# A change to a kernel

A Trainium2 kernel in raw Bass. Each change is traced through the code before it is run; then its result is given, and at the end why.

## The inputs

From the reference program:

~~~python
kernel_name = 'mk_sandwich_d4_jaxref_r4_fef1c5'
~~~

The reference program's inputs, by name, type and shape:

~~~text
L0_attn_x: float32 [8, 512, 256]
L0_attn_norm1_w: float32 [256]
L0_attn_norm2_w: float32 [256]
L0_attn_conv_w: float32 [256, 4]
L0_attn_conv_b: float32 [256]
L0_attn_wq: float32 [256, 256]
L0_attn_wk: float32 [256, 256]
L0_attn_wv: float32 [256, 256]
L0_attn_wb: float32 [256, 16]
L0_attn_wa: float32 [256, 16]
L0_attn_wo: float32 [256, 256]
L0_attn_wg: float32 [256, 691]
L0_attn_wu: float32 [256, 691]
L0_attn_wd: float32 [691, 256]
L0_ffn_router_w: float32 [256, 16]
L0_ffn_wg_r: float32 [16, 256, 64]
L0_ffn_wu_r: float32 [16, 256, 64]
L0_ffn_wd_r: float32 [16, 64, 256]
L0_ffn_wg_s: float32 [2, 256, 128]
L0_ffn_wu_s: float32 [2, 256, 128]
L0_ffn_wd_s: float32 [2, 128, 256]
L1_attn_fw_in_w: float32 [1024, 256]
L1_attn_fw_conv_w: float32 [512, 1, 4]
L1_attn_fw_conv_b: float32 [512]
L1_attn_fw_xproj_w: float32 [48, 512]
L1_attn_fw_dt_w: float32 [512, 16]
L1_attn_fw_dt_b: float32 [512]
L1_attn_fw_Alog: float32 [512, 16]
L1_attn_fw_Dp: float32 [512]
L1_attn_fw_out_w: float32 [256, 512]
L1_attn_bw_in_w: float32 [1024, 256]
L1_attn_bw_conv_w: float32 [512, 1, 4]
L1_attn_bw_conv_b: float32 [512]
L1_attn_bw_xproj_w: float32 [48, 512]
L1_attn_bw_dt_w: float32 [512, 16]
L1_attn_bw_dt_b: float32 [512]
L1_attn_bw_Alog: float32 [512, 16]
L1_attn_bw_Dp: float32 [512]
L1_attn_bw_out_w: float32 [256, 512]
L1_attn_proj_w: float32 [256, 512]
L1_attn_proj_b: float32 [256]
L1_attn_ln_w: float32 [256]
L1_attn_ln_b: float32 [256]
L1_ffn_router_w: float32 [8, 256]
L1_ffn_w1: float32 [8, 512, 256]
L1_ffn_w2: float32 [8, 256, 512]
L2_attn_W_hash: float32 [256, 16]
L2_attn_W_q: float32 [256, 256]
L2_attn_b_q: float32 [256]
L2_attn_W_v: float32 [256, 256]
L2_attn_b_v: float32 [256]
L2_attn_W_o: float32 [256, 256]
L2_attn_b_o: float32 [256]
L2_ffn_CB: float32 [256, 256]
L2_ffn_SCB: float32 [256]
L2_ffn_bias: float32 [256]
L3_attn_w_attn: float32 [256, 768]
L3_attn_w_proj: float32 [256, 256]
L3_attn_decay_raw: float32 [16]
L3_ffn_w_freq_real: float32 [256, 256]
L3_ffn_w_freq_imag: float32 [256, 256]
L3_ffn_bias: float32 [256]
~~~

## The kernel

This version passes the check below. Parts that the changes do not touch are left out, as marked.

~~~python
from contextlib import ExitStack
import numpy as np
import concourse.bass as bass
from concourse import mybir
F32 = mybir.dt.float32
BF16 = mybir.dt.bfloat16
I32 = mybir.dt.int32
U32 = mybir.dt.uint32
ALU = mybir.AluOpType
ACT = mybir.ActivationFunctionType
AX = mybir.AxisListType
P = 128
# ... lines 13 to 21 left out
    def mark(self, ins):
        self.n += 1
        return ins.then_inc(self.sem, 1)
# ... lines 25 to 27 left out
    def link(self, ins):
        self.mark(ins)
        self.wait()
# ... lines 31 to 34 left out
class Signals:
    def __init__(self, nc, ctx, layer):
        self.nc, self.ctx, self.layer, self.taken = nc, ctx, layer, []
    def __call__(self, name):
        self.taken.append(self.ctx.enter_context(self.nc.semaphore(f"{self.layer}_{name}")))
# ... lines 40 to 49 left out
class Core:
    def __init__(self, nc, ctx):
        self.nc = nc
        sb = lambda name, shape, dt=F32: ctx.enter_context(nc.sbuf_tensor(name, shape, dt))
        self.X = sb("X", [P, NT, DIM])
# ... lines 55 to 59 left out
        self.tmp = sb("tmp", [P, TPB, DIM])
# ... lines 61 to 69 left out
    chain.mark(dve.scalar_tensor_tensor(out=y, in0=t, scalar=1.5, in1=y, op0=ALU.subtract, op1=ALU.mult))
# ... lines 71 to 78 left out
def norm_stage(dve, chain, core, tiles, stage, eps=LN_EPS):
    if stage == 0:
        for j, tile in enumerate(tiles):
            chain.mark(dve.bn_stats(core.stats[:, j, :], tile))
    elif stage == 1:
# ... lines 84 to 94 left out
def front_stage(dve, chain, core, b, xn, xn_ready, stage):
    tiles = [core.X[:, TPB * b + j, :] for j in range(TPB)]
# ... lines 97 to 106 left out
def back_stage(dve, chain, core, b, y, stage, y_read=None):
# ... lines 108 to 111 left out
    for j in range(TPB):
        last = dve.tensor_scalar(core.tmp[:, j, :], y[:, j, :], core.mv[:, j, 0:1], core.rs[:, 0, j:j + 1],
# ... lines 114 to 120 left out
    xb = core.X[:, bass.ds(TPB * b, TPB), :]
    chain.mark(dve.tensor_tensor(xb, xb, core.tmp[:, :, :], ALU.add))
def back(dve, chain, core, b, y, y_read=None):
# ... lines 124 to 132 left out
def prologue(core, ctx, x_dram):
    nc = core.nc
    core.first_loaded, core.x_loaded = (ctx.enter_context(nc.semaphore(n)) for n in ("first_loaded", "x_loaded"))
    blank = ctx.enter_context(nc.semaphore("ident_steps"))
    with nc.Block() as block:
        @block.sync
        def _(sp):
            for rows, tiles, done in ((slice(0, 1), slice(0, TPB), core.first_loaded), (slice(1, BATCH), slice(TPB, NT), core.x_loaded)):
                sp.dma_start(core.X[:, tiles, :], x_dram[rows].rearrange("b (j p) d -> p (b j) d", p=P)).then_inc(done, 16)
# ... lines 142 to 150 left out
def store_row(sp, core, out_dram, b, stored):
    sp.dma_start(out_dram[b].rearrange("(j p) d -> p j d", p=P), core.X[:, TPB * b:TPB * (b + 1), :]).then_inc(stored, 16)
def epilogue(core, out_dram, rows=range(BATCH)):
# ... lines 154 to 160 left out
def delta_project(core, qkv, gates, conv_w_dram, conv_b_dram, norm_w_dram, w_dram):
    nc = core.nc
    name = "proj"
    K = conv_w_dram.shape[1]
    HEADS, HD = 16, 16
    QK = 2 * DIM
    with ExitStack() as ctx:
        sb = lambda n, shape, dt=F32: ctx.enter_context(nc.sbuf_tensor(f"{name}_{n}", shape, dt))
        ps = lambda n, shape: ctx.enter_context(nc.psum_tensor(f"{name}_{n}", shape, F32))
# ... lines 170 to 176 left out
        sq = sb("sq", [P, TPB, 2 * HD, HEADS])
        norm = sb("norm", [P, 5, TPB * QK // HD])
# ... lines 179 to 188 left out
        def _(sp):
            sp.dma_start(cw[:, :, :], conv_w_dram.rearrange("(k p) n -> p k n", p=P)).then_inc(loaded, 16)
            with nc.allow_non_contiguous_dma(reason="two short vectors"):
# ... lines 192 to 195 left out
        def _(pe):
# ... lines 197 to 200 left out
            def row(b, last=False, more=True):
                pe.wait_ge(xc_ready, b + 1)
                for j in range(TPB):
                    wait_from(pe, tile_read, 3 * (TPB * b + j - 1))
                    for half, (lo, hi) in enumerate(((0, QK), (QK, 3 * DIM + 2 * HEADS))):
# ... lines 206 to 215 left out
        def _(act):
# ... lines 217 to 224 left out
            def row(b, last=False, more=True):
# ... lines 226 to 230 left out
                for j in range(TPB):
                    act.wait_ge(tile_ready, TPB * b + j + 1)
                    heads = bass.ds(HEADS * b, HEADS)
                    for c in range(3):
                        src = pq[:, j % 2, c // 2, c % 2 * DIM:c % 2 * DIM + DIM].rearrange("p (h e) -> p e h", e=HD)
                        act.activation(qkv[:, j, c * HD:(c + 1) * HD, heads], src, ACT.Copy).then_inc(qk_ready if c == 1 else tile_read, 1)
# ... lines 237 to 246 left out
        def _(pool):
# ... lines 248 to 250 left out
            def row(b):
                pool.wait_ge(qk_ready, TPB * (b + 1))
                wait_from(pool, qk_done, b)
                own = qkv[:, :, 0:2 * HD, bass.ds(HEADS * b, HEADS)]
# ... lines 255 to 259 left out
        def _(dve):
            chain = Chain(dve, chain_dve)
            def front_rms(b):
                tiles = [core.X[:, TPB * b + j, :] for j in range(TPB)]
# ... lines 264 to 291 left out
            def lengths(b):
                dve.wait_ge(sq_ready, b + 1)
                chain.link(dve.tensor_reduce(norm[:, 1, :].rearrange("p (g h) -> p g h", h=HEADS), sq[:, :, :, :].rearrange("p j (c e) h -> p (j c) h e", e=HD), AX.X, ALU.add))
                chain.link(dve.tensor_scalar(norm[:, 2, :], norm[:, 1, :], 1e-6, None, ALU.add))
                rsqrt(dve, chain, norm[:, 0, :], norm[:, 2, :], norm[:, 3, :], norm[:, 4, :])
                for c in range(2):
                    part = qkv[:, :, c * HD:(c + 1) * HD, bass.ds(HEADS * b, HEADS)]
                    scale = norm[:, 0, :].rearrange("p (j c h) -> p j c h", j=TPB, c=2)[:, :, c, :]
                    last = dve.tensor_tensor(part, part, scale.unsqueeze(2).broadcast_to([P, TPB, HD, HEADS]), ALU.mult)
# ... lines 301 to 311 left out
            dve.wait_ge(loaded, 16 * 4)
            convolve(0)
            dve.wait_ge(turned, 1)
            dve.wait_ge(core.x_loaded, 16)
            front_rms(1)
            chain.restart()
            rows_but_two(dve, row)
def rows_but_two(eng, row):
    row(0)
    with eng.Fori(1, BATCH - 2) as b:
        row(b)
    row(BATCH - 2, more=False)
    row(BATCH - 1, last=True, more=False)
def delta_recurrence(core, qkv, gates):
    nc = core.nc
    name = "scan"
    HEADS, HD = 16, 16
    SPANS = SEQ // P
    HP = P // 2
    PARTS = 2 * SPANS
    DIMS = 8
    GROUPS = 3 * HD // DIMS
    G = 4
    TURNS = HP // G
    HALF = HD // 2
    AT_CONVERT, AT_SCALE, AT_OUT = 4, 11, 12
    with ExitStack() as ctx:
        sb = lambda n, shape, dt=F32: ctx.enter_context(nc.sbuf_tensor(f"{name}_{n}", shape, dt))
        ps = lambda n, shape: ctx.enter_context(nc.psum_tensor(f"{name}_{n}", shape, F32))
        sem = Signals(nc, ctx, name)
# ... lines 342 to 348 stand in the diff
        states = ps("states", [P, 2 * G, HD, HD])
        d_bank = ps("d", [P, SEQ])
        d = d_bank[:, 0:2 * HD].rearrange("p (a v) -> p a v", a=2)
        pk = ps("pk", [P, 2, DIMS, HP])
        po = ps("po", [P, 4, P])
        names = "sent taken filled scaled states_ready copied states_used o_sent o_taken chain_dve chain_pool".split()
        sent, taken, filled, scaled, states_ready, copied, states_used, o_sent, o_taken, chain_dve, chain_pool = (sem(n) for n in names)
        block = sem.block()
        PER = GROUPS + 1
        @block.tensor
        def _(pe):
            def convert(h):
                s, own = h // 2, slice(h % 2 * HP, (h % 2 + 1) * HP)
                for g in range(PER):
                    n = PER * h + g
                    wait_from(pe, taken, n - 1)
                    for i in range(DIMS if g < GROUPS else 2):
                        src = qkv[own, s, g * DIMS + i, :] if g < GROUPS else gates[own, s, i, :]
                        last = pe.transpose(pk[:, n % 2, i, :], src, core.ident[own, own])
                    last.then_inc(sent, 1)
            def turn_out(s):
                for g in range(HD // 4):
                    pe.wait_ge(states_used, 2 * TURNS * (s + 1))
                    wait_from(pe, o_taken, 4 * s + g)
                    for i in range(4):
                        last = pe.transpose(po[:, i, :], o[:, s % 2, :, 4 * g + i], core.ident[:, :])
                    last.then_inc(o_sent, 1)
            convert(0)
            for h in range(PARTS):
                if h + 1 < PARTS:
# ... lines 379 to 383 left out
        def _(act):
            def convert(h, g):
                n = PER * h + g
                if g == 0:
                    wait_from(act, states_used, TURNS * (h - 1))
                act.wait_ge(sent, n + 1)
                if g < GROUPS:
                    part, at = (1, 0, 2)[g // 2], g % 2 * DIMS
                    act.activation(kqv[:, h % 2, :, part, at:at + DIMS].rearrange("p t i -> p i t"), pk[:, n % 2, :, :],
                                   ACT.Copy).then_inc(taken, 1)
                else:
                    act.activation(ba[:, h % 2, 0:2, :], pk[:, n % 2, 0:2, :], ACT.Copy)
                    act.activation(ba[:, h % 2, 2, :], pk[:, n % 2, 0, :], ACT.Copy, scale=-1.0).then_inc(taken, 1)
            def fill(h, g):
                n = TURNS * h + g
                if g == 0:
                    act.wait_ge(scaled, h + 1)
                wait_from(act, states_ready, n - 1)
                act.activation(prod[:, n % 2 * G:(n % 2 + 1) * G, :, HD], kqv[:, h % 2, g * G:(g + 1) * G, 2, :], ACT.Copy).then_inc(filled, 1)
            def copy_states(n):
                own = slice(n % 2 * G, (n % 2 + 1) * G)
                act.wait_ge(states_ready, n + 1)
                wait_from(act, states_used, n - 1)
                act.activation(seen[:, own, :, :], states[:, own, :, :], ACT.Copy).then_inc(copied, 1)
            def take_out(s, g):
                act.wait_ge(o_sent, 4 * s + g + 1)
                act.activation(qkv[:, s, 4 * g:4 * g + 4, :], po[:, :, :], ACT.Copy).then_inc(o_taken, 1)
            for g in range(PER):
                convert(0, g)
            for h in range(PARTS):
                for g in range(TURNS):
                    fill(h, g)
                    if h + g > 0:
                        copy_states(TURNS * h + g - 1)
                    if AT_CONVERT <= g < AT_CONVERT + PER and h + 1 < PARTS:
                        convert(h + 1, g - AT_CONVERT)
                    if h >= 2 and h % 2 == 0 and AT_OUT <= g < AT_OUT + 4:
                        take_out(h // 2 - 1, g - AT_OUT)
            copy_states(TURNS * PARTS - 1)
            for g in range(4):
                take_out(SPANS - 1, g)
        @block.gpsimd
        def _(pool):
            chain = Chain(pool, chain_pool)
            def scale(h):
# ... lines 429 to 438 stand in the diff
                if h % 2 == 0 and g == 0:
                    wait_from(pool, o_sent, 4 * (h // 2 - 1))
                tokens = slice(g * G, (g + 1) * G)
                chain.link(pool.tensor_tensor(times_q[:, :, :, :], seen[:, n % 2 * G:(n % 2 + 1) * G, :, :],
                                              kqv[:, h % 2, tokens, 1, :].unsqueeze(2).broadcast_to([P, G, HD, HD]), ALU.mult))
                width = HD // 2
                while width > 1:
                    chain.link(pool.tensor_tensor(times_q[:, :, :, 0:width], times_q[:, :, :, 0:width],
                                                  times_q[:, :, :, width:2 * width], ALU.add))
                    width //= 2
                at = h % 2 * HP + g * G
                pool.tensor_tensor(o[:, h // 2 % 2, at:at + G, :], times_q[:, :, :, 0], times_q[:, :, :, 1], ALU.add).then_inc(states_used, 1)
                pool.wait_ge(states_used, n + 1)
            scale(0)
            for h in range(PARTS):
                for g in range(TURNS):
                    outputs(h, g)
                    if g == AT_SCALE and h + 1 < PARTS:
                        scale(h + 1)
        @block.vector
        def _(dve):
# ... lines 460 to 466 stand in the diff
                        dve.wait_ge(scaled, 2 * s + part + 1)
                    if t % G == 0:
# ... lines 469 to 502 stand in the diff
            with dve.Fori(1, SPANS) as s:
                span(s)
            dve.memset(d[:, 0, :], 0.0).then_inc(states_ready, 1)
def delta_finish(core, o, wo_dram, norm_w_dram, wg_dram, wu_dram, wd_dram):
    nc = core.nc
    AT_OUTPUTS, AT_MIX, AT_NORMALISED = 0, 1, 4
    name = "fin"
    HEADS, HD = 16, 16
    I = wg_dram.shape[1]
    NB = -(-I // P)
    sizes = [min(P, I - P * m) for m in range(NB)]
    with ExitStack() as ctx:
        sb = lambda n, shape, dt=F32: ctx.enter_context(nc.sbuf_tensor(f"{name}_{n}", shape, dt))
        ps = lambda n, shape: ctx.enter_context(nc.psum_tensor(f"{name}_{n}", shape, F32))
        sem = Signals(nc, ctx, name)
        xn = sb("xn", [P, TPB, DIM])
        os = sb("os", [P, TPB, DIM])
        oT = sb("oT", [P, KC, SEQ])
        h, hn = sb("h", [P, 2, TPB, DIM]), sb("hn", [P, TPB, DIM])
        hnT = sb("hnT", [P, 2, KC, SEQ])
        y = sb("y", [P, TPB, DIM])
        act_g, mid = sb("act_g", [P, 2, SEQ]), sb("mid", [P, 2, SEQ])
        wo, wg, wu = sb("wo", [P, KC, DIM]), sb("wg", [P, KC, I]), sb("wu", [P, KC, I])
        wd, nw = sb("wd", [P, NB, DIM]), sb("nw", [P, KC])
        sq = sb("sq", [P, TPB])
        pt = ps("pt", [P, KC, SEQ])
        pgu = ps("pgu", [P, 2, 2, SEQ])
        py = ps("py", [P, TPB, DIM])
        loaded = sem("loaded")
        os_ready, o_sent, oT_ready, mix_ready, hn_ready, hn_sent, hnT_ready = (
# ... lines 533 to 547 left out
        def _(pool):
            def row(b):
                wait_from(pool, o_sent, b)
                pool.tensor_copy(os[:, :, :].rearrange("p j (h e) -> p j h e", e=HD),
# ... lines 552 to 556 left out
        def _(pe):
# ... lines 558 to 571 left out
            def row(b, p, first=False, last=False, more=True):
                def up(m):
# ... lines 574 to 576 left out
                    for i, w in enumerate((wg, wu)):
# ... lines 578 to 631 left out
        def _(dve):
            chain = Chain(dve, chain_dve)
            def residual(b):
                tiles = [core.X[:, TPB * b + j, :] for j in range(TPB)]
# ... lines 636 to 640 left out
            def normalise(b, p, part):
# ... lines 642 to 649 left out
                elif part == 1:
# ... lines 651 to 698 left out
def fused_moe_layer(core, router_dram, wg_dram, wu_dram, wd_dram, spread_dram):
    nc = core.nc
    E = router_dram.shape[1]
    NB = wg_dram.shape[1] // P
    ROWS = spread_dram.shape[0]
    AT_TURN, AT_LOGITS, AT_WEIGHTS = 3, 5, 7
    name = "moe0"
    with ExitStack() as ctx:
        sb = lambda n, shape, dt=F32: ctx.enter_context(nc.sbuf_tensor(f"{name}_{n}", shape, dt))
        ps = lambda n, shape: ctx.enter_context(nc.psum_tensor(f"{name}_{n}", shape, F32))
# ... lines 709 to 714 left out
        spread = sb("spread", [ROWS, NB, P])
# ... lines 716 to 719 left out
        at = sb("at", [P, TPB, 8], U32)
# ... lines 721 to 730 left out
        py = ps("py", [P, TPB, DIM])
# ... lines 732 to 739 left out
        def _(sp):
            sp.dma_start(wr[:, :, :], router_dram.rearrange("(k p) n -> p k n", p=P)).then_inc(router_loaded, 16)
            sp.dma_start(spread[:, :, :], spread_dram).then_inc(loaded, 16)
# ... lines 743 to 753 left out
        def _(pe):
# ... lines 755 to 775 left out
            def row(b, p, first=False, last=False, more=True):
                def up(m):
# ... lines 778 to 780 left out
                    for i, w in enumerate((wg, wu)):
# ... lines 782 to 786 left out
                    pe.matmul(pr[:, :], spread[:, m, :], combT[:, p, :], start=True, stop=True).then_inc(gu_ready, 1)
# ... lines 788 to 846 left out
        def _(dve):
# ... lines 848 to 851 left out
            def shift(b):
                dve.wait_ge(logits_ready, b + 1)
                pl = spare[:, 0:TPB * E].rearrange("p (j e) -> p j e", e=E)
                chain.link(dve.tensor_reduce(total[:, 0, :], pl, AX.X, ALU.max))
                dve.tensor_tensor(logit[:, :, :], pl, total[:, 0, :].unsqueeze(2).broadcast_to([P, TPB, E]),
                                  ALU.subtract).then_inc(shifted, 1)
            def weigh(b):
                dve.wait_ge(exps_ready, b + 1)
                chain.mark(dve.tensor_reduce(total[:, 1, :], prob[:, :, :], AX.X, ALU.add))
# ... lines 861 to 903 left out
def row_stats(dve, chain, core, first, end, ready):
    own = slice(first, end)
    for t in range(first, end):
        chain.mark(dve.bn_stats(core.row_stats[:, t, :], core.X[:, t, :]))
# ... lines 908 to 911 left out
    y, v, half, t = (core.row_rs[:, i, own] for i in range(4))
# ... lines 913 to 915 left out
def finish_stage(dve, chain, core, b, y, rows, stage):
    tiles = [y[:, j, :] for j in range(TPB)]
    wide = lambda i: rows[:, i, :].unsqueeze(1).broadcast_to([P, TPB, DIM])
# ... lines 919 to 921 left out
    elif stage % NORM_STAGES:
        norm_stage(dve, chain, core, tiles, stage % NORM_STAGES - 1)
    else:
# ... lines 925 to 930 left out
        else:
            xb = core.X[:, bass.ds(TPB * b, TPB), :]
            chain.mark(dve.tensor_tensor(xb, xb, y, ALU.add))
FINISH_STAGES = 2 * NORM_STAGES + 1
def finish(dve, chain, core, b, y, rows, stages=range(FINISH_STAGES)):
    for stage in stages:
        finish_stage(dve, chain, core, b, y, rows, stage)
def row_stats(dve, chain, core, first, end, ready):
    own = slice(first, end)
    for t in range(first, end):
        chain.mark(dve.bn_stats(core.row_stats[:, t, :], core.X[:, t, :]))
# ... lines 942 to 945 left out
    y, v, half, t = (core.row_rs[:, i, own] for i in range(4))
# ... lines 947 to 949 left out
def finish_stage(dve, chain, core, b, y, rows, stage):
    tiles = [y[:, j, :] for j in range(TPB)]
    wide = lambda i: rows[:, i, :].unsqueeze(1).broadcast_to([P, TPB, DIM])
# ... lines 953 to 955 left out
    elif stage % NORM_STAGES:
        norm_stage(dve, chain, core, tiles, stage % NORM_STAGES - 1)
    else:
# ... lines 959 to 964 left out
        else:
            xb = core.X[:, bass.ds(TPB * b, TPB), :]
            chain.mark(dve.tensor_tensor(xb, xb, y, ALU.add))
FINISH_STAGES = 2 * NORM_STAGES + 1
def finish(dve, chain, core, b, y, rows, stages=range(FINISH_STAGES)):
    for stage in stages:
        finish_stage(dve, chain, core, b, y, rows, stage)
def mamba_direction(core, name, flipped, c_dram, part_dram, w, proj_dram, post=None):
    nc = core.nc
    CI = w["Alog"].shape[0] // P
    N = w["Alog"].shape[1]
    R = w["dt_w"].shape[0]
    K = w["conv_w"].shape[1]
    XD = w["xproj_w"].shape[1]
    Q = 2
    NQ = N // Q
    STEPS = NQ * CI
    REUSE = 4
# ... lines 983 to 991 left out
    with ExitStack() as ctx:
        sb = lambda n, shape, dt=F32: ctx.enter_context(nc.sbuf_tensor(f"{name}_{n}", shape, dt))
        ps = lambda n, shape: ctx.enter_context(nc.psum_tensor(f"{name}_{n}", shape, F32))
# ... lines 995 to 1010 left out
        G = sb("G", [P, REUSE, Q, SEQ])
        cat = xn.rearrange("p (k j) n -> p k (j n)", k=KC)
        y = core.tmp
# ... lines 1014 to 1016 left out
        B = ps("B", [P, 2, Q, SEQ])
        py = ps("py", [P, 2, SEQ])
# ... lines 1019 to 1038 left out
        def _(sp):
            for dst, src in ((alog, w["Alog"]), (in_w, w["in_w"]), (cw, w["conv_w"])):
                sp.dma_start(dst[:, :, :], src.rearrange("(k p) n -> p k n", p=P)).then_inc(loaded, 16)
            with nc.allow_non_contiguous_dma(reason="short vectors"):
                for i, n in enumerate(("conv_b", "dt_b", "Dp")):
# ... lines 1044 to 1047 left out
            if post:
                for i, v in enumerate(post):
                    sp.dma_start(rows[:, i, :], row_of(v).broadcast_to([P, DIM])).then_inc(late_loaded, 16)
# ... lines 1051 to 1053 left out
            def row(b):
                sp.wait_ge(c_stored, 16 * (b + 1))
                for s in range(STEPS):
                    q = s % NQ
                    wait_from(sp, hc_ready, STEPS * b + s - RING + 1)
                    sp.dma_start(Cs[:, s % RING, :, :], c_dram[b % 2, Q * q:Q * q + Q, :].rearrange("(a n) t -> a (n t)", a=1)
                                 .broadcast_to([P, Q * SEQ])).then_inc(c_loaded[s % RING], 16)
# ... lines 1061 to 1084 left out
        def _(pe):
# ... lines 1086 to 1092 left out
            def add_up(b, s):
# ... lines 1094 to 1098 left out
                for i in range(Q):
                    done = pe.matmul(py[:, c % 2, :], core.ident[:, :], G[:, s % REUSE, i, :], start=False, stop=q == NQ - 1 and i == Q - 1)
# ... lines 1101 to 1131 left out
            def dt(b, c):
# ... lines 1133 to 1135 left out
                elif c == 1:
# ... lines 1137 to 1181 left out
            def row(b, p, first=False, last=False, more=True):
                for s in range(STEPS):
                    if s + 1 < STEPS:
                        spread_b(b, p, s + 1)
                    elif not last:
# ... lines 1187 to 1189 left out
                    elif not first:
# ... lines 1191 to 1209 left out
        def _(act):
# ... lines 1211 to 1287 left out
            def row(b, p, first=False, last=False, more=True):
                for s in range(STEPS):
                    if s + AHEAD < STEPS:
                        decay(b, p, s + AHEAD)
                    elif not last:
# ... lines 1293 to 1306 left out
        def _(pool):
# ... lines 1308 to 1317 left out
            def normalise(b):
# ... lines 1319 to 1321 left out
                for j in range(TPB):
                    t = TPB * b + j
                    last = pool.tensor_scalar(xn[:, j, :], core.X[:, t, :], core.row_mv[:, t, 0:1], core.row_rs[:, 0, t:t + 1],
# ... lines 1325 to 1345 left out
            def head(b, p, s):
                for at, slot in enumerate(POOL_AT["conv"]):
# ... lines 1348 to 1357 left out
            def row(b, p, first=False, last=False, more=True):
                for s in range(STEPS):
                    pool.wait_ge(scanned, STEPS * b + s + 1)
                    pool.wait_ge(c_loaded[s % RING], 16 * (STEPS // RING) * b + 16 * (s // RING + 1))
                    pool.tensor_tensor(G[:, s % REUSE, :, :], G[:, s % REUSE, :, :], Cs[:, s % RING, :, :], ALU.mult).then_inc(hc_ready, 1)
# ... lines 1363 to 1369 left out
            spread = lambda at: core.ident_bf[:, at:at + N].unsqueeze(2).broadcast_to([P, N, P])
            pool.tensor_tensor(pick[:, :, :], spread(32), spread(64), ALU.add).then_inc(pick_half, 1)
            pool.wait_ge(pick_half, 1)
            pool.tensor_tensor(pick[:, :, :], pick[:, :, :], spread(96), ALU.add).then_inc(consts, 1)
            pool.wait_ge(loaded, LOADS)
            for c in range(CI):
                pool.tensor_tensor(skip[:, c, :], core.ident[:, :], vec[:, 2, c:c + 1].broadcast_to([P, P]), ALU.mult).then_inc(consts, 1)
# ... lines 1377 to 1381 left out
        def _(dve):
# ... lines 1383 to 1414 left out
            def drive(b, p, s):
# ... lines 1416 to 1419 left out
                dve.tensor_tensor(B[:, s % 2, :, :], B[:, s % 2, :, :], du[:, p, c, :].unsqueeze(1).broadcast_to([P, Q, SEQ]),
                                  ALU.mult).then_inc(g_ready, 1)
            def scan(b, s):
# ... lines 1423 to 1426 left out
                dve.tensor_tensor_scan(flat(G[:, s % REUSE, :, :]), flat(dA[:, s % RING, :, :]), flat(B[:, s % 2, :, :]), 0.0, ALU.mult, ALU.add
                                       ).then_inc(scanned, 1)
            def row(b, p, first=False, last=False, more=True):
                for s in range(STEPS):
                    drive(b, p, s)
                    for c in chunk_read_at(s):
# ... lines 1433 to 1435 left out
                        elif not first:
# ... lines 1437 to 1463 left out
def rows_in_pairs(eng, row):
    row(0, 0, first=True)
    with eng.Fori(0, (BATCH - 4) // 2) as pair:
        row(pair * 2 + 1, 1)
        row(pair * 2 + 2, 0)
# ... lines 1469 to 1471 left out
def mamba_layer(core, fw, bw, proj_w, proj_b, ln_w, ln_b):
    nc = core.nc
    SCAN_N = fw["Alog"].shape[1]
    c_rows = nc.dram_tensor("c_rows", (2, 2, SCAN_N, SEQ), F32, kind="Internal").ap()
    part = nc.dram_tensor("part", (P, NT, DIM), F32, kind="Internal").ap()
# ... lines 1477 to 1479 left out
def expert_mlp_layer(core, router_dram, w1_dram, w2_dram, part_dram, post):
    nc = core.nc
    E, _, H = w1_dram.shape
# ... lines 1483 to 1486 left out
    with ExitStack() as ctx:
        sb = lambda n, shape, dt=F32: ctx.enter_context(nc.sbuf_tensor(f"{name}_{n}", shape, dt))
        ps = lambda n, shape: ctx.enter_context(nc.psum_tensor(f"{name}_{n}", shape, F32))
# ... lines 1490 to 1497 left out
        at = sb("at", [P, TPB, 8], U32)
# ... lines 1499 to 1509 left out
        py = ps("py", [P, 2, TPB, DIM])
# ... lines 1511 to 1518 left out
        def _(sp):
            sp.dma_start(wr[:, :, :], router_dram.rearrange("(k p) n -> p k n", p=P)).then_inc(loaded, 16)
            for i in range(2):
                part = slice(i * E // 2, (i + 1) * E // 2)
# ... lines 1523 to 1526 left out
            for i, v in enumerate(post):
                sp.dma_start(rows[:, i, :], row_of(v).broadcast_to([P, DIM])).then_inc(rows_loaded, 16)
# ... lines 1529 to 1605 left out
        def _(dve):
# ... lines 1607 to 1622 left out
            def weigh(b, p):
# ... lines 1624 to 1627 left out
                for i, to in enumerate((gate[:, p], second)):
# ... lines 1629 to 1666 left out
def bucket_attention_layer(core, hash_dram, wq_dram, bq_dram, wv_dram, bv_dram, wo_dram, bo_dram, limits_dram, pick_dram):
    nc = core.nc
    name = "lsh"
    HEADS, HD = 8, 32
    SPAN = P // HEADS
    BIG = 1e30
    SCALE = float(np.float32(1.0) / np.sqrt(HD).astype(np.float32))
    UNITS = HEADS * TPB
    QUADS, GROUPS = 4, 2
    BLOCKS, RING, COUNTS = UNITS // QUADS, 3, 8
    SIDES = (((0, 0, 1, 1), (0, 1, 0, 1)), ((0, 2, 1, 2), (2, 0, 2, 1)))
    ROUNDS = (("sum", 1), ("spread", 1), ("q", 0), ("q", 1), ("y", 0), ("y", 1), ("x", 0), ("x", 1), ("hash", 0), ("angle", 0),
              ("sum", 0), ("spread", 0), ("v", 0), ("v", 1))
# ... lines 1680 to 1690 left out
    def rounds_of(first=False, last=False, more=True, tail=False):
        gone = ("y",) * first + ("q", "v") * (last or tail) + ("x", "hash", "angle") * (tail or not more)
        done = (("sum", 1), ("spread", 1)) * first + (("sum", 0), ("spread", 0)) * tail
# ... lines 1694 to 1701 left out
    def rounds_in(slot, b, p, first, last, more, tail):
        if slot not in SLOT_OF_ROUND:
            return []
        kind, part = ROUNDS[SLOT_OF_ROUND.index(slot)]
        present = rounds_of(first, last, more, tail)
        if (kind, part) not in present:
            return []
        number = rounds_before(b) + present.index((kind, part))
        own = (-1, 1 - p) if part else (0, p)
        ahead, parity = {"sum": own, "spread": own, "y": (-1, 1 - p), "q": (1, 1 - p), "v": (1, 1 - p)}.get(kind, (2, p))
# ... lines 1712 to 1716 left out
    def spread_round(b, g):
        return rounds_before(b + g) + rounds_of(**flags(b + g)).index(("spread", g))
# ... lines 1719 to 1722 left out
    with ExitStack() as ctx:
        sb = lambda n, shape, dt=F32: ctx.enter_context(nc.sbuf_tensor(f"{name}_{n}", shape, dt))
        ps = lambda n, shape: ctx.enter_context(nc.psum_tensor(f"{name}_{n}", shape, F32))
# ... lines 1726 to 1740 left out
        before = sb("before", [P, COUNTS, SEQ], BF16)
# ... lines 1742 to 1746 left out
        top = sb("top", [P, 4, 2])
# ... lines 1748 to 1750 left out
        pick, recipT, spread = sb("pick", [QUADS, P]), sb("recipT", [QUADS, SEQ]), sb("spread", [P, SEQ])
        oT = sb("oT", [P, KC, SEQ])
        y = core.tmp
# ... lines 1754 to 1763 left out
        parts_dram = nc.dram_tensor("lsh_query_parts", (3, HEADS, HD, SEQ), BF16, kind="Internal").ap()
# ... lines 1765 to 1769 left out
        def _(sp):
# ... lines 1771 to 1774 left out
            for i, vec in enumerate((bv_dram, bo_dram)):
                sp.dma_start(rows[:, i, :], row_of(vec).broadcast_to([P, DIM])).then_inc(s.loaded, 16)
# ... lines 1777 to 1784 left out
            def stacked(b, half):
                done = s.late_loaded if half else s.early_loaded
                wait_from(sp, s.score_ready, UNITS * b - (0 if half else UNITS // 2))
                heads = slice(half * HEADS // 2, (half + 1) * HEADS // 2)
                for turn in range(2):
                    for side in range(2):
                        for row, part in enumerate(SIDES[turn][side]):
                            sp.dma_start(stack[row * HD:(row + 1) * HD, turn, side, heads, :],
                                         parts_dram[part, heads].rearrange("h d t -> d h t")).then_inc(done, 16)
            def angles(b, heads):
# ... lines 1795 to 1798 left out
                for h in heads:
                    wait_from(sp, s.compared, UNITS * (b - 1) + UNITS // 2 * (h % 2 + 1))
                    sp.dma_start(others[:, h, :], angle_dram[b % 2, h:h + 1, :].broadcast_to([P, SEQ])).then_inc(others_ready[h], 16)
# ... lines 1802 to 1815 left out
        def _(pool):
# ... lines 1817 to 1823 left out
            def tie(b, block):
# ... lines 1825 to 1827 left out
                pool.tensor_tensor(tied[:, at:at + QUADS, :], same[:, at:at + QUADS, :], later[:, :].unsqueeze(1).broadcast_to([P, QUADS, P]),
# ... lines 1829 to 1853 left out
        def _(pe):
# ... lines 1855 to 1863 left out
            def use_spare(number, kind, part, b, p, steps=(0, 1)):
# ... lines 1865 to 1875 left out
                elif not long:
# ... lines 1877 to 1896 left out
                if kind == "spread":
                    last = pe.matmul(spare[:, :], pick[:, :], recipT[:, :], start=True, stop=True)
                last.then_inc(s.spare_sent, 1)
            def count(b, block):
# ... lines 1901 to 1905 left out
                for h, j, at in heads:
                    own = slice(h // 2 * 2 * SPAN, (h // 2 + 1) * 2 * SPAN)
                    pe.matmul(ranks[own, :], mine[:, h, own], before[:, at, :], start=block == 0, stop=False, skip_group_check=True)
                for h, j, at in heads:
                    own = slice(h // 2 * 2 * SPAN, (h // 2 + 1) * 2 * SPAN)
# ... lines 1911 to 1913 left out
            def scores(b, p, n):
                h, i = unit(n)
                group = slice(h // 2 * 2 * SPAN, (h // 2 + 1) * 2 * SPAN)
# ... lines 1917 to 1922 left out
                own = slice(i * P, (i + 1) * P)
# ... lines 1924 to 1932 left out
            def weigh(b, p, block, j):
# ... lines 1934 to 1938 left out
                for r in range(QUADS):
                    h = QUADS * g + r
                    last = pe.matmul(pout[r * HD:(r + 1) * HD, g, i * P:(i + 1) * P], v[:, p, j, h * HD:(h + 1) * HD],
# ... lines 1942 to 1945 left out
            def row(b, p, first=False, last=False, more=True, tail=False):
                for n in range(UNITS if not tail else SLOTS_IN_TAIL):
                    old = lambda lag: (b, p, n - lag) if n >= lag else (b - 1, 1 - p, n - lag + UNITS)
                    if not tail:
                        scores(b, p, n)
                    if (n >= 3 or not first) and not (tail and n >= 3):
                        at, _, item = old(3)
# ... lines 1953 to 1956 left out
                    if (n >= 8 or not first) and not (tail and n >= 8):
                        ob, op, at = old(8)
# ... lines 1959 to 1962 left out
            def ahead():
                for number, (kind, part, b) in enumerate(ROUNDS_AHEAD):
# ... lines 1965 to 1974 left out
        def _(act):
            def take_spare(number, kind, part, b, p):
                if kind not in ("x", "q", "angle", "sum", "spread"):
# ... lines 1978 to 1989 left out
                if kind == "spread":
                    wait_from(act, s.oT_ready, GROUPS * b + part)
                    act.activation(spread[:, :], spare[:, :], ACT.Copy).then_inc(s.spare_taken, 1)
# ... lines 1993 to 2012 left out
            for number, (kind, part, b) in enumerate(ROUNDS_AHEAD):
# ... lines 2014 to 2017 left out
        def _(dve):
            chain = Chain(dve, s.chain_dve)
            wide = lambda i: rows[:, i, :].unsqueeze(1).broadcast_to([P, 2, DIM])
            banked = spare[:, :].rearrange("p (j n) -> p j n", j=2)
            def take_spare(number, kind, part, b, p):
# ... lines 2023 to 2025 left out
                if kind == "hash":
                    pairs = spare[:, 0:TPB * 2 * HEADS].rearrange("p (j h two) -> p j h two", h=HEADS, two=2)
# ... lines 2028 to 2045 left out
            def equal(b, p, block):
# ... lines 2047 to 2051 left out
                own = angle[:, p, j, side::2].unsqueeze(2).broadcast_to([P, QUADS, P])
# ... lines 2053 to 2061 left out
            def largest(b, n):
                dve.wait_ge(s.score_ready, UNITS * b + n + 1)
                chain.link(dve.reduce_max(top[:, n % 4, 0:1], pscore[:, n % 2, :], AX.X))
                dve.tensor_scalar(top[:, n % 4, 1:2], top[:, n % 4, 0:1], -SCALE, None, ALU.mult).then_inc(s.top_ready, 1)
            def invert(b, p, g):
                dve.wait_ge(s.exp_ready, UNITS * b + UNITS // GROUPS * (g + 1))
                own = slice(QUADS * g, QUADS * (g + 1))
                dve.reciprocal(recip[:, :, own], total[:, p, :, own]).then_inc(s.sums_ready, 1)
            def normalise(b, g):
                dve.wait_ge(s.pv_ready, BLOCKS * b + TPB * (g + 1))
                dve.wait_ge(s.spare_taken, spread_round(b, g) + 1)
                dve.tensor_tensor(oT[:, g, :], pout[:, g, :], spread[:, :], ALU.mult).then_inc(s.oT_ready, 1)
# ... lines 2074 to 2097 left out
            for number, (kind, part, b) in enumerate(ROUNDS_AHEAD):
# ... lines 2099 to 2107 left out
def decay_attention_layer(core, wqk_dram, wv_dram, wo_dram, decay_dram, log_dist_dram, pick_dram):
    nc = core.nc
    name = "causal"
    HEADS, HD, ROOM = 16, 16, 32
    GROUPS, QUADS = 2, P // ROOM
# ... lines 2113 to 2116 left out
    UNITS = HEADS * TPB
# ... lines 2118 to 2124 left out
    with ExitStack() as ctx:
        sb = lambda n, shape, dt=F32: ctx.enter_context(nc.sbuf_tensor(f"{name}_{n}", shape, dt))
        ps = lambda n, shape: ctx.enter_context(nc.psum_tensor(f"{name}_{n}", shape, F32))
# ... lines 2128 to 2132 left out
        after = sb("after", [P, P])
# ... lines 2134 to 2138 left out
        top = sb("top", [P, 4])
# ... lines 2140 to 2145 left out
        y = core.tmp
# ... lines 2147 to 2153 left out
        parts_dram = nc.dram_tensor("qk_parts", (3, 2 * HEADS, HD, SEQ), BF16, kind="Internal").ap()
# ... lines 2155 to 2157 left out
        def _(sp):
# ... lines 2159 to 2161 left out
            sp.dma_start(soft[:, 0, :], row_of(decay_dram).broadcast_to([P, HEADS])).then_inc(s.loaded, 16)
            sp.dma_start(pick[:, :], pick_dram).then_inc(s.loaded, 16)
            for b in range(BATCH):
# ... lines 2165 to 2170 left out
                for half, done in enumerate((s.early_loaded, s.late_loaded)):
                    wait_from(sp, s.score_ready, UNITS * b - (UNITS // 2 if half == 0 else 0))
                    heads = slice(half * HEADS // 2, (half + 1) * HEADS // 2)
                    for side in range(2):
                        for row, part in enumerate(SIDES[side]):
                            src = parts_dram[part, side * HEADS:(side + 1) * HEADS][heads]
                            sp.dma_start(stack[row * HD:(row + 1) * HD, side, heads, :], src.rearrange("h d t -> d h t")).then_inc(done, 16)
        @block.gpsimd
        def _(pool):
            pool.memset(after[:, :], 0.0).then_inc(s.consts, 1)
            pool.memset(v[:, :, :, :, :], 0.0).then_inc(s.consts, 1)
            pool.wait_ge(s.consts, 2)
            pool.affine_select(out=after[:, :], in_=after[:, :], compare_op=ALU.is_ge, fill=BIG, base=0,
# ... lines 2184 to 2187 left out
            pool.tensor_tensor(edge, edge, after[:, :].unsqueeze(1).broadcast_to([P, HEADS, P]), ALU.add).then_inc(s.far_ready, 1)
# ... lines 2189 to 2196 left out
        def _(pe):
            def scores(b, n):
                h, i = unit(n)
                width = (i + 1) * P
# ... lines 2201 to 2205 left out
                pe.matmul(pscore[:, n % 2, 0:width], stack[:, 0, h, i * P:width], stack[:, 1, h, 0:width], start=True, stop=True
# ... lines 2207 to 2266 left out
            def slot(b, p, n, first=False, last=False, tail=False):
                old = lambda lag: (b, n - lag) if n >= lag else (b - 1, n - lag + UNITS)
                if not tail:
                    scores(b, n)
                if n >= 3 and not tail or n < 3 and not first:
                    turn(*old(3))
# ... lines 2273 to 2308 left out
        def _(act):
# ... lines 2310 to 2337 left out
            def copy_values(b, p):
                act.wait_ge(s.v_sent, b + 1)
                wait_from(act, s.pv_ready, BLOCKS * (b - 1))
                dst = v[:, p, :, :, :].rearrange("p t (q two) r -> p t q two r", two=2)
                src = pt[:, :, :].rearrange("p a (j q two e) -> p (a j) q two e", j=2, two=2, e=HD)
                for e in range(2):
                    last = act.activation(dst[:, :, :, e, e * HD:(e + 1) * HD], src[:, :, :, e, :], ACT.Copy)
                last.then_inc(s.v_ready, 1)
            def slot(b, p, n, first=False, last=False, tail=False):
                old = lambda lag: (b, n - lag) if n >= lag else (b - 1, n - lag + UNITS)
                if not tail:
                    exps(b, n)
                if n >= 3 and not tail or n < 3 and not first:
                    copy_turned(*old(3))
# ... lines 2352 to 2387 left out
        def _(dve):
# ... lines 2389 to 2402 left out
            def decayed(b, n):
                h, i = unit(n)
                width = (i + 1) * P
# ... lines 2406 to 2408 left out
                dve.tensor_tensor_reduce(out=prob[:, n % 4, 0:width], in0=far[:, h, SEQ - width:], in1=pscore[:, n % 2, 0:width],
                                         scale=1.0, scalar=LARGEST, op0=ALU.add, op1=ALU.min,
                                         accum_out=top[:, n % 4:n % 4 + 1]).then_inc(s.top_ready, 1)
            def invert_sums(b, g):
                dve.wait_ge(s.exp_ready, UNITS * b + UNITS // GROUPS * (g + 1))
                own = slice(PER_GROUP * g, PER_GROUP * (g + 1))
# ... lines 2415 to 2457 left out
def linear_layer(core, name, w_dram, scale_dram, bias_dram, dft=None, out_dram=None):
    nc = core.nc
    with ExitStack() as ctx:
        sb = lambda n, shape, dt=F32: ctx.enter_context(nc.sbuf_tensor(f"{name}_{n}", shape, dt))
# ... lines 2462 to 2473 left out
        py = ctx.enter_context(nc.psum_tensor(f"{name}_py", [P, TPB, DIM], F32))
# ... lines 2475 to 2481 left out
        def _(sp):
            sp.dma_start(bias[:, :], row_of(bias_dram).broadcast_to([P, DIM])).then_inc(loaded, 16)
# ... lines 2484 to 2487 left out
            else:
                sp.dma_start(w[:, :, :], w_dram.rearrange("(k p) n -> p k n", p=P)).then_inc(loaded, 16)
                sp.dma_start(scale[:, :], row_of(scale_dram).broadcast_to([P, DIM])).then_inc(loaded, 16)
# ... lines 2491 to 2496 left out
        def _(pe):
            pe.wait_ge(loaded, loads)
            if dft:
                pe.wait_ge(w_ready, 1)
                for part, terms in enumerate([((0, 0), (1, 1)), ((1, 0), (0, 2))]):
# ... lines 2502 to 2542 left out
        def _(dve):
# ... lines 2544 to 2553 left out
            def row(b, last):
# ... lines 2555 to 2558 left out
                if not dft:
                    chain.link(dve.scalar_tensor_tensor(out=y[:, :, :], in0=py[:, :, :], scalar=1.0 / 127.0,
                                                        in1=scale[:, :].unsqueeze(1).broadcast_to([P, TPB, DIM]),
                                                        op0=ALU.mult, op1=ALU.mult))
                src = py if dft else y
                dve.tensor_tensor(y[:, :, :], src[:, :, :], bias[:, :].unsqueeze(1).broadcast_to([P, TPB, DIM]),
# ... lines 2565 to 2573 left out
        core = Core(nc, ctx)
# ... lines 2575 to 2579 left out
        part = mamba_layer(core, side("fw"), side("bw"), a["l1a_proj"], a["l1a_proj_b"], a["l1a_ln_w"], a["l1a_ln_b"])
# ... lines 2581 to 2589 left out
def side_by_side(routed, shared):
    flat = [np.moveaxis(w, 0, 1).reshape(w.shape[1], -1) for w in (routed, shared)]
    return np.concatenate(flat, axis=1)
def shape_constants():
    spread = np.zeros((32, 10, P), np.float32)
    for m in range(8):
        spread[2 * m, m, 0:64] = 1
        spread[2 * m + 1, m, 64:128] = 1
    spread[16, 8:] = 1
# ... lines 2599 to 2606 left out
    turn = 2 * np.pi * (np.outer(n, n) % DIM) / DIM
    return {"l0f_spread": spread, "l2a_limits": limits,
# ... lines 2609 to 2612 left out
def laid_out(v):
# ... lines 2614 to 2621 left out
    for d in ("fw", "bw"):
# ... lines 2623 to 2626 left out
        xproj = np.zeros((w["xproj_w"].shape[1], 112), np.float32)
# ... lines 2628 to 2646 left out
def kernel(**inputs):
# ... lines 2648 to 2651 left out
    for name, value in laid_out({k: np.asarray(v) for k, v in inputs.items()}).items():
        arrays["in_" + name] = np.ascontiguousarray(value)
        aps[name] = nc.dram_tensor("in_" + name, value.shape, mybir.dt.from_np(value.dtype), kind="ExternalInput").ap()
# ... lines 2655 to 2657 left out
~~~

## The check

Each version is built for the chip and then run in the instruction-level simulator with its race detector on. The run must end, and the outputs must be finite and agree with the reference within bounds. A version can fail by a data race, a semaphore race, a deadlock, NaN or inf, wrong values, a read of memory that it has not written, or a refusal by the build. The simulator fills memory that was never written with NaN and refuses most reads of bytes that still belong to an earlier tile. The race detector takes semaphore waits and drains, with what follows from them, as order. Queue order serves between TensorE's matmuls and transposes, except in the row-tile case below; on another engine it does not order a compute instruction's write after an earlier compute instruction's read, whatever the distance. It also counts as data races, when nothing orders them, two engines on one PSUM bank and 32-partition quadrant, reads included; two matmuls from different row tiles of one tiling mode into one bank and quadrant; and two Pool instructions in which different Q7 cores both read or both write the same 16 partitions, the cores being counted from each operand's start partition. A wait on an engine's compute instruction covers its earlier compute instructions. Most reads of SBUF or PSUM bytes last written under another tensor's name are refused, padding included.

## Change 1, to the kernel above

~~~diff
--- before.py
+++ after.py
@@ -342,7 +342,9 @@
         kqv = sb("kqv", [P, 2, HP, 4, HD])
         ba = sb("ba", [P, 2, 3, HP])
         prod = sb("prod", [P, 2 * G, HD, HD + 1])
-        outer = sb("outer", [P, HD, HD])
+        outer = sb("outer", [P, 2, HD, HD])
+        pair = sb("pair", [P, HP // 2, HD])
+        link = sb("link", [P, HP // 2])
         seen = sb("seen", [P, 2 * G, HD, HD])
         times_q = core.tmp[:, :, :].rearrange("p g (v k) -> p g v k", k=HD)
         o = sb("o", [P, 2, P, HD])
@@ -429,10 +431,24 @@
                 pool.wait_ge(taken, PER * (h + 1))
                 own = kqv[:, h % 2, :, :, :]
                 beta, alpha, less = (ba[:, h % 2, i, :] for i in range(3))
-                spread = lambda row: row.unsqueeze(2).broadcast_to([P, HP, HD])
+                twos = lambda row: row.rearrange("p (n two) -> p n two", two=2)
+                k, x, less_k = (own[:, :, i, :].rearrange("p (n two) k -> p n two k", two=2) for i in (0, 2, 3))
+                spread = lambda row: row.unsqueeze(2).broadcast_to([P, row.shape[1], HD])
+                chain.link(pool.tensor_tensor(pair[:, :, :], k[:, :, 0, :], k[:, :, 1, :], ALU.mult))
+                width = HD // 2
+                while width > 1:
+                    chain.link(pool.tensor_tensor(pair[:, :, 0:width], pair[:, :, 0:width], pair[:, :, width:2 * width], ALU.add))
+                    width //= 2
+                chain.link(pool.tensor_tensor(link[:, :], pair[:, :, 0], pair[:, :, 1], ALU.add))
                 chain.link(pool.tensor_tensor(less, less, alpha, ALU.mult))
+                chain.link(pool.tensor_tensor(link[:, :], link[:, :], twos(less)[:, :, 1], ALU.mult))
+                chain.link(pool.tensor_tensor(twos(less)[:, :, 1], twos(less)[:, :, 1], twos(alpha)[:, :, 0], ALU.mult))
                 chain.link(pool.tensor_tensor(own[:, :, 3, :], own[:, :, 0, :], spread(less), ALU.mult))
-                pool.tensor_tensor(own[:, :, 2, :], own[:, :, 2, :], spread(beta), ALU.mult).then_inc(scaled, 1)
+                chain.link(pool.tensor_tensor(own[:, :, 2, :], own[:, :, 2, :], spread(beta), ALU.mult))
+                chain.link(pool.tensor_tensor(pair[:, :, :], less_k[:, :, 0, :], spread(link[:, :]), ALU.mult))
+                chain.link(pool.tensor_tensor(less_k[:, :, 1, :], less_k[:, :, 1, :], pair[:, :, :], ALU.add))
+                chain.link(pool.tensor_tensor(pair[:, :, :], x[:, :, 0, :], spread(link[:, :]), ALU.mult))
+                pool.tensor_tensor(x[:, :, 1, :], x[:, :, 1, :], pair[:, :, :], ALU.add).then_inc(scaled, 1)
             def outputs(h, g):
                 n = TURNS * h + g
                 pool.wait_ge(copied, n + 1)
@@ -460,7 +476,7 @@
             chain = Chain(dve, chain_dve)
             chain.mark(dve.memset(states[:, 2 * G - 1, :, :], 0.0))
             def span(s, first=False):
-                for t in range(P):
+                for t in range(0, P, 2):
                     part, at = t // HP, t % HP
                     n, now, old = t // G, t % (2 * G), (t - 1) % (2 * G)
                     if at == 0:
@@ -469,34 +485,39 @@
                         dve.wait_ge(filled, 2 * TURNS * s + n + 1)
                         wait_from(dve, copied, 2 * TURNS * s + n - 1)
                     halves = [slice(i * HALF, (i + 1) * HALF) for i in range(2)]
-                    key = lambda i: kqv[:, part, at, i, :].unsqueeze(1).broadcast_to([P, HALF, HD])
+                    key = lambda i: kqv[:, part, at:at + 2, i, :].unsqueeze(2).broadcast_to([P, 2, HALF, HD])
+                    both = slice(now, now + 2)
+                    tells = t % G == 0 and not (n == 0 and first)
                     base = chain.n
                     def after(step):
                         dve.wait_ge(chain_dve, base + step)
                     for i, half in enumerate(halves):
-                        if t % G != 1 or n == 0 and first:
-                            if t > 0:
-                                after(i - 1)
-                        elif i == 0:
-                            after(0)
-                        else:
-                            dve.wait_ge(states_ready, 2 * TURNS * s + n)
-                        chain.mark(dve.tensor_tensor(prod[:, now, half, 0:HD], states[:, old, half, :], key(3), ALU.mult))
+                        if t > 0:
+                            after(i - 1)
+                        chain.mark(dve.tensor_tensor(prod[:, both, half, 0:HD], states[:, old, half, :].unsqueeze(1).broadcast_to([P, 2, HALF, HD]),
+                                                     key(3), ALU.mult))
                     for i, half in enumerate(halves):
                         after(1 + i)
-                        chain.mark(dve.tensor_reduce(d[:, t % 2, half], prod[:, now, half, :], AX.X, ALU.add))
+                        chain.mark(dve.tensor_reduce(d[:, :, half], prod[:, both, half, :], AX.X, ALU.add))
                     for i, half in enumerate(halves):
                         after(3 + i)
-                        chain.mark(dve.tensor_tensor(outer[:, half, :], d[:, t % 2, half].unsqueeze(2).broadcast_to([P, HALF, HD]),
+                        chain.mark(dve.tensor_tensor(outer[:, :, half, :], d[:, :, half].unsqueeze(3).broadcast_to([P, 2, HALF, HD]),
                                                      key(0), ALU.mult))
                     for i, half in enumerate(halves):
                         after(5 + i)
                         ins = dve.scalar_tensor_tensor(out=states[:, now, half, :], in0=states[:, old, half, :],
-                                                       scalar=ba[:, part, 1, at:at + 1], in1=outer[:, half, :], op0=ALU.mult, op1=ALU.add)
-                        if t % G == 0 and i == 1 and not (n == 0 and first):
+                                                       scalar=ba[:, part, 1, at:at + 1], in1=outer[:, 0, half, :], op0=ALU.mult, op1=ALU.add)
+                        if tells and i == 1:
                             ins.then_inc(states_ready, 1)
                         else:
                             chain.mark(ins)
+                    for i, half in enumerate(halves):
+                        if tells and i == 1:
+                            dve.wait_ge(states_ready, 2 * TURNS * s + n)
+                        else:
+                            after(7 + i)
+                        chain.mark(dve.scalar_tensor_tensor(out=states[:, now + 1, half, :], in0=states[:, now, half, :],
+                                                            scalar=ba[:, part, 1, at + 1:at + 2], in1=outer[:, 1, half, :], op0=ALU.mult, op1=ALU.add))
                 chain.restart()
             chain.restart()
             span(0, True)
~~~

### Trace

1. Hunks in order.
 - Allocation: `outer` goes from [P,HD,HD] to [P,2,HD,HD]. `pair` [P,32,16] and `link` [P,32] are new in SBUF.
 - Pool `scale(h)`: ten more operations on `ba[:, h%2, 2]`, `kqv` parts 2 and 3, `pair` and `link`. `scaled` moves to the last one.
 - DVE `span`: the step becomes 2. `key` and the `prod`, `d` and `outer` operands cover two tokens. The first-step wait branches are replaced.
 - DVE tail: the even state update keeps the `states_ready` increment. Two odd updates are added, with their own waits.

2. Sizes. `times_q` splits `core.tmp` [P,TPB,DIM] as g=4 and 16×16, so TPB=4, DIM=256, SEQ=512, SPANS=4, PARTS=8 and TURNS=16. The 128 columns of `qkv` are 16 heads × BATCH 8, so NT=32.

3. Does the space hold? Bytes per partition:
 - X 32768, tmp 4096, `qkv` 4·48·128·4 = 98304, `gates` 4096, `kqv` 32768, `ba` 1536.
 - `prod` 8704, `outer` 2048, `pair` 2048, `link` 128, `seen` 8192, `o` 16384.
 - The sum is 211072. About 208 KiB is 212992, so 1920 remain.
 - The hidden Core buffers are `ident` (512), `ident_bf` (probably 256), `stats`, `mv` and `rs` (about 192). These make 960 and fit.
 - If `row_stats`, `row_mv` and `row_rs` (768+256+512) are also live here, the total is 213568, which is 576 over.

 The allocating lines and the exact usable limit are left out. The growth is 3200 bytes. This stays an open risk, not a finding.

4. Is the algebra right? Before, d_t = βx_t + less_t·(S k_t) with less = −βα, and S_t = α_t S + d_t k_tᵀ. For the odd token, S_t k' = α_t S k' + d_t (k·k'). Hence d' = βx' + less'·α_t·S k' + link·d_t, with link = (k·k')·less'.
 - The code multiplies `link` by `twos(less)[:, :, 1]` before that column is multiplied by the even alpha, which is the needed order.
 - `less_k` odd then gains `less_k` even × link, and x odd gains scaled x even × link.
 - Both use the even values after their own scaling and add only to the odd ones, so the even inputs stay unchanged.
 - The convert map `(1, 0, 2)[g // 2]` puts k in part 0 and v in part 2, as the indices 0 and 2 expect.

5. Is the Pool fold sound? Sixteen products go to widths 8, 4 and 2, then columns 0 and 1 are added into `link`. Every operation but the last is `chain.link`, which waits. The last reads `pair` and only increments `scaled`. Does the next `scale` overwrite `pair` unordered? Twelve `outputs` calls (g 0..11) with completion waits lie between, and a wait on a later Pool instruction covers this one. All Pool operands start at partition 0, so each Q7 core stays on its own partitions. `fill` at g=0 and DVE at t=0 and t=64 wait for `scaled`, which is now the end of the work.

6. Chain numbers in an ordinary pair: prod 1,2; reduce 3,4; outer 5,6; even state 7,8; odd state 9,10. In a telling pair the even half 1 is not marked, so the odd halves are 8,9.
 - `after(1+i)`, `after(3+i)` and `after(5+i)` name each half's producer.
 - Odd half 0 waits for 7, the even half 0. Odd half 1 waits for 8, or for `states_ready` ≥ 32s+n when telling.
 - The next pair's `after(-1)` and `after(0)` name the previous odd halves in both cases (8,9 of 9 or 9,10 of 10).
 - t=0 has no wait, and `chain.restart()` precedes it. Its body is left out, but its position is unchanged.

7. Does `states_ready` count right? In span 0 there is none at t=0; t=4 gives 1, t=8 gives 2 and t=124 gives 31. Span 1 at t=0 gives 32 = 32·1+0, and t=60 (n=15) gives 47. In span 3, t=124 gives 127. The final memset gives 128, which `copy_states(127)` needs. The waits match and all increments come from DVE in queue order.

8. Write after read on DVE, where queue order does not count.
 - `d` is now reused in every pair. The previous readers, outer 5 and 6, were waited for by `after(5+i)`.
 - `outer[:, 1]` is read by the odd updates, which the next prod waits cover. `outer[:, 0]` is read by the even updates: half 0 is covered by 7, half 1 by 8 or `states_ready`.
 - `prod` slots return after eight tokens, long after the waits on their reduces.
 - `states` slots return after eight tokens too, with the same cover.

9. ACT against DVE in PSUM. A state slot is 1 KiB, so a group of four is two whole banks. `copy_states(n)` starts at `states_ready` ≥ n+1, raised by the even update of t=4(n+1). Does any later DVE operation touch group n's banks? Slot old is read by the prods and the even updates, all at or before the incrementing instruction. The odd updates read `states[now]` and write `now + 1`, in group n+1's banks. Group n+2 reuses the banks only after `copied` ≥ n+1, hence copy n. This closes the bank question.
 The last odd state of group n comes before that increment, so the copy sees it.

10. `fill(n)` overwrites column HD of block n%2 after `states_ready` ≥ n-1, that is, after t=4(n-1), when group n-2's reduces are complete. A pair never straddles a group, since t is even and G is 4. DVE at group n needs fill n, and of DVE's work fill n needs only group n-1's first pair, so no cycle arises between them. `kqv` and `ba` reuse goes through `states_used`, which still follows the last reader of each part.

11. Operand rules. Three free dimensions occur already in `lengths`, also on DVE `tensor_tensor`. Each Vector operation has at most one PSUM tensor input: `states` or `d`, with `kqv` or `outer` in SBUF. The Trainium skill's PSUM page allows only one such input, so this is respected. PSUM writes are fp32. `now` is at most 6, so `both` stays within eight slots. `outer`, `pair` and `link` are written under their own names before each read.

12. Weighing. No race, deadlock or wrong value follows from the printed lines. The riskiest new access is the odd update reading `states[:, now]` after a telling even update, closed by `dve.wait_ge(states_ready, 2 * TURNS * s + n)`. The remaining danger is the SBUF total, which would be met first, at the build, if the hidden row buffers are live. The forecast is a pass, with that reservation.

Verdict before the run: it passes the check (chance of passing: 69 in 100).

### Result

The version was refused by the build.

~~~text
AssertionError: ran out of SBUF while allocating tensor scan_o (dt.float32[128, 2, 128, 16]); need 16384B, have 15648B (base=213696, top=229344)
  line 2597, in whole_network: delta_layer(core, a["l0a_conv_w"], a["l0a_conv_b"], a["l0a_norm1_w"], a["l0a_norm2_w"], a["l0a_wqkvba"], a["l0a_wo"],
  line 715, in delta_layer: delta_recurrence(core, qkv, gates)
  line 350, in delta_recurrence: o = sb("o", [P, 2, P, HD])
  line 339, in <lambda>: sb = lambda n, shape, dt=F32: ctx.enter_context(nc.sbuf_tensor(f"{name}_{n}", shape, dt))
~~~

## Trying a fix

The build stops at `scan_o`: it needs 16384 bytes per partition and 15648 remain between base 213696 and top 229344, so 736 are missing. Step 3 left this total as an open risk. The change adds 1024 bytes through `outer`, 2048 through `pair` and 128 through `link`, 3200 together; without them `o` would fit. `pair` is the largest addition and sets off the overrun. A repair has to free at least 736 bytes. `core.tmp` serves the printed scan code only as `times_q`, on Pool, and each `outputs` call waits for its last reader before `scale` starts, so `pair` can live there. Sharing needs one more order: the next `outputs` must not overwrite `core.tmp` while the last operation of `scale` reads `pair`. A wait on `scaled` supplies it.

~~~diff
--- before.py
+++ after.py
@@ -344,5 +344,5 @@
         prod = sb("prod", [P, 2 * G, HD, HD + 1])
         outer = sb("outer", [P, 2, HD, HD])
-        pair = sb("pair", [P, HP // 2, HD])
+        pair = core.tmp[:, 0:2, :].rearrange("p g (n k) -> p (g n) k", k=HD)
         link = sb("link", [P, HP // 2])
         seen = sb("seen", [P, 2 * G, HD, HD])
@@ -450,4 +450,5 @@
                 chain.link(pool.tensor_tensor(pair[:, :, :], x[:, :, 0, :], spread(link[:, :]), ALU.mult))
                 pool.tensor_tensor(x[:, :, 1, :], x[:, :, 1, :], pair[:, :, :], ALU.add).then_inc(scaled, 1)
+                pool.wait_ge(scaled, h + 1)
             def outputs(h, g):
                 n = TURNS * h + g
~~~

Dropping the 2048-byte allocation leaves 17696 bytes before `scan_o`, so 1312 remain after it. Two rows of `core.tmp` hold exactly the 32 by 16 elements of `pair`. The wait on `scaled` counts h + 1 and closes the new write-after-read hazard; it depends only on Pool's own operation, so it adds no cycle. Remaining risks are the merged view and a fault in the paired DVE steps that the build stop hid; both seem smaller than the space fault. Chance of passing: 82 in 100.

The patched version passed the check.

The run confirms that the patched version fits and passes the check; it was not run on a chip. The patch cures the fault. The view supplies the space and the wait on `scaled` orders its reuse, but no run tested either hunk alone. The try's statement that `pair` sets off the overrun needs a limit: its 2048 bytes alone would fit in the 2464 that were free before the change, and so would the 1152 of `outer` and `link`; `pair` and the growth of `outer` together, 3072 bytes, do not. It gives up a buffer of `pair`'s own and the freedom to issue the next `outputs` before `scale`'s last operation ends. The paired update is kept whole.

## Why change 1 failed

The deciding rule is the allocator's, taken from the message: a tensor must end at or below top. Before the change the base would be 210496 and `o` would end at 226880, so 2464 bytes stayed free. That margin was the only protection of these lines, and the change outgrew it. In that kernel `scale` did not touch `core.tmp`, so in the printed lines of the recurrence only the `outputs` calls used it.

On a chip. The build refuses this version, so no program exists and nothing reaches a chip.

The trace in hindsight. The forecast was wrong, and step 3 is where it turned. Its listed buffers do add up to 211072 bytes, but it used this sum against 212992 with about 960 bytes assumed for the rest, then named a second case 576 bytes over and chose neither.

The message gives base 213696 where the trace's buffers before `o` total 194688, a difference of 19008. If 16384 of that is the descriptor scratch, which is likely, 2624 bytes belong to other buffers. Against 1920 bytes free that is over by 704, and the 32 bytes between 229376 and top 229344 make 736.

The helpers read `core.stats`, `core.mv`, `core.rs`, `core.row_stats`, `core.row_mv` and `core.row_rs` from the `Core` object, which is likely built once for all layers. Counting the row buffers as live was therefore the better-supported case, and it already gave an overflow.

Step 1 also miscounts: `scale` runs eleven more Pool operations, 14 against 3, not ten. Step 5 counts twelve `outputs` calls between two `scale` calls. That holds only from `scale(0)` to `scale(1)`; between later ones there are sixteen. Neither slip has an effect on the result.

To carry over. When a change adds SBUF tensors to a kernel within a few KiB of full, count every buffer that the shared `core` object is seen to hold as live. If that case exceeds the limit, let the forecast follow it.
